# Replacing repeated waits on the constants semaphore in the layer-norm statistics and the token-kernel group loop with engine instructions

A Trainium2 kernel in raw Bass, reviewed for correctness before it was run.

## The reference

~~~python
import numpy as np
import jax
import jax.numpy as jnp
def _softmax(x, axis=-1):
    return jax.nn.softmax(x, axis=axis)
def _gelu(x):
    return jax.nn.gelu(x, approximate=True)
def _silu(x):
    return jax.nn.silu(x)
def _sigmoid(x):
    return jax.nn.sigmoid(x)
def _layernorm(x, axis=-1, eps=1e-05):
    m = jnp.mean(x, axis=axis, keepdims=True)
    v = jnp.var(x, axis=axis, keepdims=True)
    return (x - m) / jnp.sqrt(v + eps)
def _scatter_add(tgt, idx, src, axis=0):
    return tgt.at[idx].add(src)
def _segment_sum(src, seg, n):
    return jax.ops.segment_sum(src, seg, n)
kernel_name = 'mk_early_fusion_embed_d1_tok_img4096_r4_28623c'
def setup_inputs(seed: int=0):
    np.random.seed(seed)
    _w = jnp.asarray
    def _rec_inputs():
        import jax
        import jax.numpy as jnp
        _rk = jax.random.key(seed)
        x = -0.00348982 + 0.707501 * jax.random.normal(jax.random.fold_in(_rk, 1), (8, 128, 64, 2), jnp.float32)
        x_txt = jax.random.randint(jax.random.fold_in(_rk, 51), (8, 512), 0, 64, jnp.int32)
        return (x, x_txt)
    x, x_txt = _rec_inputs()
    def _L0_tok_setup():
        import jax, jax.numpy as jnp
        import numpy as np
        H, N, S, CH, LEN = (128, 64, 128, 1, 1024)
        def _s4d_kernel(log_dt, C, B, inv_A_real, A_imag, L):
            dt = jnp.exp(log_dt)
            Cc = C[..., 0] + 1j * C[..., 1]
            Bc = B[..., 0] + 1j * B[..., 1]
            A = -jnp.exp(inv_A_real) + 1j * A_imag
            rep = H // A.shape[0]
            A = jnp.tile(A, (rep, 1))
            Bc = jnp.tile(Bc, (rep, 1))
            dtA = A * dt[:, None]
            Cc = Bc[None, :, :] * Cc
            Cc = Cc * (jnp.exp(dtA) - 1.0) / A
            ell = jnp.arange(L, dtype=jnp.float32)
            V = jnp.exp(dtA[:, :, None] * ell)
            K = 2.0 * jnp.einsum('chn,hnl->chl', Cc, V).real
            return K.astype(jnp.float32)
        key = jax.random.key(seed)
        k1, k2 = jax.random.split(key, 2)
        log_dt = jax.random.uniform(k1, (H,), minval=float(np.log(0.001)), maxval=float(np.log(0.1))).astype(jnp.float32)
        inv_A_real = jnp.full((S, N), float(np.log(0.5)), dtype=jnp.float32)
        A_imag = jnp.tile((np.pi * jnp.arange(N, dtype=jnp.float32))[None, :], (S, 1))
        B = jnp.stack([jnp.ones((S, N), jnp.float32), jnp.zeros((S, N), jnp.float32)], axis=-1)
        C = (jax.random.normal(k2, (CH, H, N, 2)) * 0.5 ** 0.5).astype(jnp.float32)
        return {'log_dt': log_dt, 'C': C, 'B': B, 'inv_A_real': inv_A_real, 'A_imag': A_imag, 'L': LEN}
    _L0_tok_all = _L0_tok_setup()
    _L0_tok_in = {k: v for k, v in _L0_tok_all.items() if k in ('log_dt', 'B', 'inv_A_real', 'A_imag')}
    del _L0_tok_all
    def _L0_txt_setup():
        import jax, jax.numpy as jnp
        import numpy as np
        VOCAB = 64
        HDC_DIM = 1024
        DECAY = 0.95
        B, T = (8, 512)
        def _encode_trigrams(char_codebook, idx):
            chars = char_codebook[idx]
            chars_m1 = jnp.roll(chars, 1, axis=1).at[:, 0, :].set(0.0)
            chars_m2 = jnp.roll(chars, 2, axis=1).at[:, :2, :].set(0.0)
            trigrams = chars * jnp.roll(chars_m1, 1, axis=-1) * jnp.roll(chars_m2, 2, axis=-1)
            return 0.7 * trigrams + 0.3 * chars
        def _decay_matrix(T, dtype):
            i = jnp.arange(T)
            diffs = (i[:, None] - i[None, :]).astype(dtype)
            m = jnp.where(diffs >= 0, jnp.asarray(DECAY, dtype) ** diffs, 0.0)
            return m / jnp.sum(m, axis=-1, keepdims=True)
        key = jax.random.key(seed)
        k_cb, k_idx = jax.random.split(key)
        cb = jnp.sign(jax.random.normal(k_cb, (VOCAB, HDC_DIM), dtype=jnp.float32))
        cb = jnp.where(cb == 0, 1.0, cb)
        idx = jax.random.randint(k_idx, (B, T), 0, VOCAB)
        return {'char_codebook': cb, 'idx': idx}
    _L0_txt_all = _L0_txt_setup()
    _L0_txt_in = {k: v for k, v in _L0_txt_all.items() if k in ('char_codebook',)}
    del _L0_txt_all
    def _L0_attn_setup():
        import jax, jax.numpy as jnp
        import numpy as np
        BLOCK_H = 32
        BLOCK_W = 32
        N_FEAT = 1024
        K_FEAT = 1024
        key = jax.random.key(seed)
        k1, k2, k3 = jax.random.split(key, 3)
        data = jax.random.normal(k1, (4, 256, K_FEAT), dtype=jnp.float32)
        weight = jax.random.normal(k2, (N_FEAT, K_FEAT), dtype=jnp.float32) * 0.02
        nb, kb = (N_FEAT // BLOCK_H, K_FEAT // BLOCK_W)
        block_pattern = jax.random.randint(k3, (nb, kb), 0, 2, dtype=jnp.int32)
        mask = jnp.repeat(jnp.repeat(block_pattern, BLOCK_H, axis=0), BLOCK_W, axis=1)
        return {'data': data, 'weight': weight, 'mask': mask}
    _L0_attn_all = _L0_attn_setup()
    _L0_attn_in = {k: v for k, v in _L0_attn_all.items() if k in ('weight', 'mask')}
    del _L0_attn_all
    def _L0_ffn_setup():
        import jax, jax.numpy as jnp
        import numpy as np
        B, S = (4, 512)
        IN, OUT = (1024, 1024)
        SPARSITY = 0.05
        ALPHA = 1.0
        def _dequant(base_packed, scales):
            low = base_packed & 15
            high = base_packed >> 4 & 15
            offs = jnp.stack([low, high], axis=-1).reshape(base_packed.shape[0], -1)
            return (offs.astype(jnp.float32) - 8.0) * scales
        key = jax.random.key(seed)
        k1, k2, k3, k4, k5 = jax.random.split(key, 5)
        x = jax.random.normal(k1, (B, S, IN), dtype=jnp.float32)
        base_packed = jax.random.randint(k2, (OUT, IN // 2), 0, 64, dtype=jnp.int32)
        scales = jax.random.uniform(k3, (OUT, 1), dtype=jnp.float32, minval=0.001, maxval=0.02)
        mask = jax.random.bernoulli(k4, SPARSITY, (OUT, IN))
        w_ortho = jax.random.normal(k5, (OUT, IN), dtype=jnp.float32) * 0.01 * mask
        return {'x': x, 'base_packed': base_packed, 'scales': scales, 'w_ortho': w_ortho}
    _L0_ffn_all = _L0_ffn_setup()
    _L0_ffn_in = {k: v for k, v in _L0_ffn_all.items() if k in ('base_packed', 'scales', 'w_ortho')}
    del _L0_ffn_all
    return {'x': x, 'x_txt': x_txt, 'L0_tok_log_dt': _L0_tok_in['log_dt'], 'L0_tok_B': _L0_tok_in['B'], 'L0_tok_inv_A_real': _L0_tok_in['inv_A_real'], 'L0_tok_A_imag': _L0_tok_in['A_imag'], 'L0_txt_char_codebook': _L0_txt_in['char_codebook'], 'L0_attn_weight': _L0_attn_in['weight'], 'L0_attn_mask': _L0_attn_in['mask'], 'L0_ffn_base_packed': _L0_ffn_in['base_packed'], 'L0_ffn_scales': _L0_ffn_in['scales'], 'L0_ffn_w_ortho': _L0_ffn_in['w_ortho']}
def reference(x, x_txt, L0_tok_log_dt, L0_tok_B, L0_tok_inv_A_real, L0_tok_A_imag, L0_txt_char_codebook, L0_attn_weight, L0_attn_mask, L0_ffn_base_packed, L0_ffn_scales, L0_ffn_w_ortho):
    import jax
    import jax.numpy as jnp
    def _L0_tok_ref(log_dt, C, B, inv_A_real, A_imag, L):
        import jax, jax.numpy as jnp
        import numpy as np
        H, N, S, CH, LEN = (128, 64, 128, 1, 1024)
        def _s4d_kernel(log_dt, C, B, inv_A_real, A_imag, L):
            dt = jnp.exp(log_dt)
            Cc = C[..., 0] + 1j * C[..., 1]
            Bc = B[..., 0] + 1j * B[..., 1]
            A = -jnp.exp(inv_A_real) + 1j * A_imag
            rep = H // A.shape[0]
            A = jnp.tile(A, (rep, 1))
            Bc = jnp.tile(Bc, (rep, 1))
            dtA = A * dt[:, None]
            Cc = Bc[None, :, :] * Cc
            Cc = Cc * (jnp.exp(dtA) - 1.0) / A
            ell = jnp.arange(L, dtype=jnp.float32)
            V = jnp.exp(dtA[:, :, None] * ell)
            K = 2.0 * jnp.einsum('chn,hnl->chl', Cc, V).real
            return K.astype(jnp.float32)
        return _s4d_kernel(log_dt, C, B, inv_A_real, A_imag, L)
    def _L0_txt_ref(char_codebook, idx):
        import jax, jax.numpy as jnp
        import numpy as np
        VOCAB = 64
        HDC_DIM = 1024
        DECAY = 0.95
        B, T = (8, 512)
        def _encode_trigrams(char_codebook, idx):
            chars = char_codebook[idx]
            chars_m1 = jnp.roll(chars, 1, axis=1).at[:, 0, :].set(0.0)
            chars_m2 = jnp.roll(chars, 2, axis=1).at[:, :2, :].set(0.0)
            trigrams = chars * jnp.roll(chars_m1, 1, axis=-1) * jnp.roll(chars_m2, 2, axis=-1)
            return 0.7 * trigrams + 0.3 * chars
        def _decay_matrix(T, dtype):
            i = jnp.arange(T)
            diffs = (i[:, None] - i[None, :]).astype(dtype)
            m = jnp.where(diffs >= 0, jnp.asarray(DECAY, dtype) ** diffs, 0.0)
            return m / jnp.sum(m, axis=-1, keepdims=True)
        hdc = _encode_trigrams(char_codebook, idx)
        M = _decay_matrix(hdc.shape[1], hdc.dtype)
        return jnp.einsum('ts,bsd->btd', M, hdc)
    def _L0_attn_ref(data, weight, mask):
        import jax, jax.numpy as jnp
        import numpy as np
        BLOCK_H = 32
        BLOCK_W = 32
        N_FEAT = 1024
        K_FEAT = 1024
        N, K = weight.shape
        nb, kb = (N // BLOCK_H, K // BLOCK_W)
        block_mask = mask.reshape(nb, BLOCK_H, kb, BLOCK_W).astype(jnp.float32).sum(axis=(1, 3)) > 0
        elem_mask = jnp.repeat(jnp.repeat(block_mask, BLOCK_H, axis=0), BLOCK_W, axis=1)
        w_masked = weight * elem_mask.astype(weight.dtype)
        out = jnp.einsum('bsk,nk->bsn', data, w_masked)
        return out
    def _L0_ffn_ref(x, base_packed, scales, w_ortho):
        import jax, jax.numpy as jnp
        import numpy as np
        B, S = (4, 512)
        IN, OUT = (1024, 1024)
        SPARSITY = 0.05
        ALPHA = 1.0
        def _dequant(base_packed, scales):
            low = base_packed & 15
            high = base_packed >> 4 & 15
            offs = jnp.stack([low, high], axis=-1).reshape(base_packed.shape[0], -1)
            return (offs.astype(jnp.float32) - 8.0) * scales
        w = _dequant(base_packed, scales) + ALPHA * w_ortho
        return jnp.einsum('bsi,oi->bso', x, w)
    h = _L0_tok_ref(L0_tok_log_dt, x, L0_tok_B, L0_tok_inv_A_real, L0_tok_A_imag, 1024)
    h = jnp.concatenate([h, _L0_txt_ref(L0_txt_char_codebook, x_txt)], axis=1)
    h = h + _L0_attn_ref(_layernorm(h, axis=-1), L0_attn_weight, L0_attn_mask)
    h = h + _L0_ffn_ref(_layernorm(h, axis=-1), L0_ffn_base_packed, L0_ffn_scales, L0_ffn_w_ortho)
    return h
_drawn_inputs = setup_inputs
def setup_inputs(seed=0):
    import zlib
    import numpy as np
    out = dict(_drawn_inputs(seed))
    spreads = {'L0_tok_inv_A_real': (-0.6931471824645996, 0.2)}
    factors = {}
    for name, (base, spread) in spreads.items():
        noise = np.random.default_rng([zlib.crc32(name.encode()), seed]).standard_normal(out[name].shape)
        drawn = base * np.exp(spread * noise) if base else spread * noise
        out[name] = jnp.asarray(drawn.astype(out[name].dtype))
    for name, factor in factors.items():
        out[name] = (out[name] * factor).astype(out[name].dtype)
    return out
~~~

## The kernel before

This version passed the check below.

Parts that the change does not touch are left out, as marked.

~~~python
from contextlib import ExitStack
import concourse.bass as bass
from concourse import mybir
ALU = mybir.AluOpType
ACT = mybir.ActivationFunctionType
AX = mybir.AxisListType
F32 = mybir.dt.float32
F16 = mybir.dt.float16
I32 = mybir.dt.int32
P = 128
EPS = 1e-5
DECAY = 0.95
TOP = float(2 ** 15)
ZS = 1024.0
EXPONENT = 0x7F800000
MAGIC = 12582912.0
LOG2E = 1.4426950408889634
LN2_HI, LN2_LO = 0.693359375, -2.12194440e-4
INV_2PI = 0.15915494309189535
PI2_A = 6.28125
PI2_B = round((6.283185307179586 - PI2_A) * 2 ** 21) / 2 ** 21
PI2_C = 6.283185307179586 - PI2_A - PI2_B
PI_DOWN = 3.1415925
RSQRT = 1597463007.0
EXP_POLY = [1 / 5040, 1 / 720, 1 / 120, 1 / 24, 1 / 6, 0.5, 1.0, 1.0]
def fusion_kernel(nc, x, x_txt, log_dt, B, inv_A_real, A_imag, codebook, weight, mask,
                  packed, scales, ortho, out):
    CH, H, N, _ = x.shape
    NB, T = x_txt.shape
    V, D = codebook.shape
    KT = D // P
    HD = D // 2
    TILES = T // P
    CW = 2 * P
    H2 = H // 2
    HG = 8
    GROUPS = H2 // HG
    LOGS = 10
    CONSTS = 12
    LA = 7
    assert D == 1024 and V == 64 and 2 * V == P and N == 64 and H == P
    assert TILES == 4 and CH % 4 == 0 and GROUPS == NB == 8
    with ExitStack() as ctx:
        def sb(name, shape, dt):
            return ctx.enter_context(nc.sbuf_tensor(name, shape, dt))
        def ps(name, shape, dt):
            return ctx.enter_context(nc.psum_tensor(name, shape, dt))
        def sem(name):
            return ctx.enter_context(nc.semaphore(name))
# ... lines 50 to 53 left out
        s_lo = [sb(f"s_lo{n}", [P, KT, CW], F16) for n in range(2)]
        tok = sb("tok", [P, KT, CH, H], F32)
        hrow = [sb(f"hrow{n}", [P, D], F32) for n in range(TILES)]
        z = sb("z", [P, D], F32)
        z_hi = sb("z_hi", [P, KT, P], F16)
        z_lo = sb("z_lo", [P, KT, P], F16)
        ident = sb("ident", [P, P], F32)
        ones = sb("ones", [P, P], F32)
        blocks = sb("blocks", [P, P], F32)
        decay = sb("decay", [P, CW], F32)
# ... lines 64 to 87 left out
        mv = [sb(f"mv{n}", [P, 2], F32) for n in range(2)]
        ln = [sb(f"ln{n}", [P, 8], F32) for n in range(2)]
        U = sb("U", [P, HG, 2, P], F32)
        Ut = sb("Ut", [P, HG, 2, P // 2], F32)
        Y = sb("Y", [P, HG, 2, KT, CH], F32)
        Yb = sb("Yb", [P, HG, 2, 2, KT * CH], F32)
        C = sb("C", [P, CH, 2, H2], F32)
        ein = sb("ein", [P, 2, H2], F32)
        prm = sb("prm", [P, 3, H2], F32)
        zg = sb("zg", [P, 2, LOGS, HG], F32)
        zp = sb("zp", [P, 2, LOGS, H2], F32)
        psT = ps("psT", [P, 2, HD], F32)
        psA = ps("psA", [P, 2, HD], F32)
# ... lines 101 to 112 left out
        MB = 3
# ... lines 114 to 117 left out
        x_nat = U[0:H2, :, :, :].rearrange("p a b c -> p (a b c)")
        ai_nat = Yb[0:H2, 0, :, :, :].rearrange("p a b c -> p (a b c)")
        b_nat = Yb[0:H2, 1, :, :, :].rearrange("p a b c -> p (a b c)")
        NT = LOGS * H2
        uf = U[:, :, :, :].rearrange("p a b c -> p (a b c)")
        yf = Yb[:, :, :, :, :].rearrange("p a b c d -> p (a b c d)")
        tmp = [uf[:, n * NT:(n + 1) * NT] for n in range(3)] + [yf[:, n * NT:(n + 1) * NT] for n in range(3)]
        ld_cb, ld_pk, ld_sc, ld_tok, ld_x = (sem(n) for n in ("ld_cb", "ld_pk", "ld_sc", "ld_tok", "ld_x"))
# ... lines 126 to 129 left out
        stored = [sem(f"stored{n}") for n in range(TILES)]
        consts = sem("consts")
        dstep = sem("dstep")
        col_ready, row_laid, top_ready, top_spread = (
# ... lines 134 to 157 left out
        LNS, LN_VAR, LN_OUT = 8, 3, 8
# ... lines 159 to 165 left out
        NBT = NB + CH // TILES
# ... lines 167 to 190 left out
        def _(sp):
# ... lines 192 to 201 left out
            for hh in range(2):
# ... lines 203 to 207 left out
                sp.dma_start(ein[hh * N:(hh + 1) * N, 0, :],
                             log_dt[hh * H2:(hh + 1) * H2].rearrange("(a h) -> a h", a=1).broadcast_to([N, H2]))\
                    .then_inc(ld_tok, 16)
                sp.dma_start(x_nat.rearrange("p (c q) -> p c q", c=CH)[:, :, hh * P:(hh + 1) * P],
                             x[:, hh * H2:(hh + 1) * H2, :, :].rearrange("c h n r -> h c (n r)"))\
                    .then_inc(ld_x, 16)
# ... lines 214 to 248 left out
        def _(pe):
            def spread_max(n, col):
                pe.wait_ge(col_ready, n)
                pe.matmul(psA[0:1, 0, 0:P], col, ident[:, :], start=True, stop=True).then_inc(row_laid, 1)
                pe.wait_ge(top_ready, n)
                pe.matmul(psA[:, 1, 0:1], ones[0:1, :], one_max[0:1, 0:1], start=True, stop=True)\
                    .then_inc(top_spread, 1)
            def gather(q, d, par):
# ... lines 257 to 311 left out
            def token_group(g):
                pe.wait_ge(uy_ready, g + 1)
                for u in range(HG):
                    for ri in range(2):
                        mm = pe.matmul(psT[:, u // 4, (u % 4) * P:(u % 4 + 1) * P], U[:, u, ri, :],
                                       Yb[:, u, ri, :, :].rearrange("p a b -> p (a b)"),
                                       start=(ri == 0), stop=(ri == 1))
                    if u % 4 == 3:
                        mm.then_inc(kmm_done, 1)
            def turn_weights(l, nat):
# ... lines 322 to 328 left out
                pe.wait_ge(w_lo[l], 2 * KT)
            pe.wait_ge(consts, CONSTS)
            spread_max(1, cs[:, 0:1])
            pe.wait_ge(sig_ready, 1)
# ... lines 333 to 345 left out
            for half in range(2):
                for m in range(CH):
                    c, ri = half * (CH // 2) + m // 2, m % 2
                    src = x_nat.rearrange("p (c m r) -> p c m r", c=CH, r=2)[:, c, :, ri]
                    mm = pe.transpose((psT if half == 0 else psB)[:, 1, m * H2:(m + 1) * H2], src, small)
                mm.then_inc(tok_turned, 1)
# ... lines 352 to 405 left out
        def _(act):
# ... lines 407 to 442 left out
            def tile(g, j):
# ... lines 444 to 462 left out
                def std(l):
                    act.wait_ge(ln_step[l], LNS * i + LN_VAR)
                    act.activation(ln[l][:, 5:6], mv[l][:, 1:2], ACT.Sqrt, bias=eps[:, :])\
                        .then_inc(std_ready[l], 1)
                for h in range(2):
# ... lines 468 to 490 left out
                after(act, t2_done, 2 * i)
                act.activation(z[:, :], hrow[j][:, :], ACT.Identity, bias=ln[1][:, 4:5],
                               scale=ln[1][:, 3:4]).then_inc(z_ready, 1)
                slot_in(3)
                slot_out(3)
                group = group_of(g, j)
                if group is not None:
                    for b in range(2):
                        act.wait_ge(kmm_done, 2 * group + b + 1)
                        first = HG * group + 4 * b
                        act.activation(
                            tok_heads[:, :, :, bass.ds(first, 4)].rearrange("p m a u -> p u a m"),
# ... lines 503 to 524 left out
        def _(dve):
# ... lines 526 to 543 left out
                                       ALU.mult, ALU.add))
                link(dve.tensor_scalar(w[:, 6:7], w[:, 5:6], TOP / 2, None, ALU.mult))
                power_of_two(w[:, 1:2], w[:, 6:7])
                link(dve.reciprocal(w[:, 2:3], w[:, 1:2]))
                if l == 1:
                    link(dve.tensor_scalar(w[:, 7:8], w[:, 2:3], 1.0 / ZS, None, ALU.mult))
            def weights_low(l, w):
                for m in range(2 * KT):
                    k, half = m // 2, m % 2
                    dve.wait_ge(w_hi[l], m + 1)
                    part = slice(half * HD, (half + 1) * HD)
                    dve.scalar_tensor_tensor(out=w[1][:, k, part], in0=turn_bank(m), scalar=ws[l][:, 1:2],
                                             in1=w[0][:, k, part], op0=ALU.mult, op1=ALU.subtract)\
                        .then_inc(w_lo[l], 1)
            def one_hot(q, par):
                cols = CW if par == 0 else CW + 2
                loaded = 16 * (q // 2 + 1) if isinstance(q, int) else 16 * batch_of[0]
                dve.wait_ge(ld_idx[par], loaded)
                after(dve, c0_done, KT * (q - 1))
                dve.tensor_scalar(hot[par][:, CW + 2 - cols:CW + 2], idx[par][:, :], pidf[:, 0:1], None,
                                  ALU.is_equal).then_inc(hot_ready, 1)
            batch_of = [None]
            def encode(q, d, par, i):
                n = KT * q + d
                dve.wait_ge(c1_ready, n + 1)
                dve.tensor_tensor(prod[:, :], c1s[:, :], psG[:, 0, CW:2 * CW], ALU.mult).then_inc(prod_ready, 1)
                dve.wait_ge(prod_ready, n + 1)
                dve.wait_ge(c0_done, n + 1)
                dve.scalar_tensor_tensor(out=enc[:, :], in0=prod[:, :], scalar=cs[:, 9:10], in1=psG[:, 1, 0:CW],
                                         op0=ALU.add, op1=ALU.mult).then_inc(enc_ready, 1)
                dve.wait_ge(enc_ready, n + 1)
                if i is not None and d % 4 == 0:
                    after(dve, l1_done, 2 * i)
                if par == 1:
                    dve.wait_ge(scanned, n - KT + 1)
                dve.tensor_tensor_scan(s32[par][:, d, :], decay[:, :], enc[:, :],
                                       0.0 if par == 0 else s32[0][:, d, CW - 1:CW],
                                       ALU.mult, ALU.add).then_inc(scanned, 1)
            def low(n, par, d):
                dve.wait_ge(hi_ready, n + 1)
                dve.tensor_tensor(s_lo[par][:, d, :], s32[par][:, d, :], s_hi[par][:, d, :], ALU.subtract)\
                    .then_inc(lo_ready, 1)
            dve.wait_ge(ld_cb, 32)
            dve.tensor_reduce(cs[:, 0:1], cb_nat[:, :], AX.X, ALU.max, apply_absolute_value=True)\
                .then_inc(col_ready, 1)
            dve.wait_ge(consts, CONSTS)
            link(dve.tensor_tensor_scan(sig[:, HD:HD + CW], decay[:, :], sig[:, 0:CW], 0.0, ALU.mult, ALU.add))
            dve.tensor_tensor_scan(sig[:, HD + CW:D], decay[:, :], sig[:, CW:HD], sig[:, HD + CW - 1:HD + CW],
                                   ALU.mult, ALU.add).then_inc(sig_ready, 1)
            dve.wait_ge(consts, CONSTS)
            for par in range(2):
                link(dve.memset(hot[par][:, 0:2], 0.0))
            one_hot(0, 0)
            spread_max(1)
            link(dve.tensor_scalar(cs[:, 1:2], psA[:, 1, 0:1], 1e-30, None, ALU.max))
            link(dve.reciprocal(cs[:, 2:3], cs[:, 1:2]))
            link(dve.tensor_scalar(cs[:, 4:5], cs[:, 2:3], TOP, None, ALU.mult))
            power_of_two(cs[:, 3:4], cs[:, 4:5])
            link(dve.reciprocal(cs[:, 5:6], cs[:, 3:4]))
            cb_scale_steps = steps[0]
            link(dve.tensor_scalar(cs[:, 6:7], cs[:, 1:2], cs[:, 1:2], 0.7, ALU.mult, ALU.mult))
            link(dve.tensor_scalar(cs[:, 6:7], cs[:, 6:7], 0.3, cs[:, 1:2], ALU.add, ALU.mult))
            link(dve.reciprocal(cs[:, 7:8], cs[:, 6:7]))
            link(dve.tensor_scalar(cs[:, 7:8], cs[:, 7:8], TOP * (1 - DECAY), None, ALU.mult))
            power_of_two(cs[:, 7:8], cs[:, 7:8])
            link(dve.tensor_tensor(cs[:, 10:11], cs[:, 7:8], cs[:, 5:6], ALU.mult))
            link(dve.tensor_scalar(cs[:, 9:10], cs[:, 10:11], 0.3, None, ALU.mult))
            link(dve.tensor_scalar(cs[:, 11:12], cs[:, 10:11], cs[:, 5:6], 0.7, ALU.mult, ALU.mult))
            dve.tensor_tensor(cs[:, 8:9], cs[:, 11:12], cs[:, 5:6], ALU.mult).then_inc(cb_scaled, 1)
            for n, (to, of) in enumerate(((slice(2, D + 2), slice(0, D)), (slice(0, 2), slice(D - 2, D)))):
                dve.wait_ge(cb_hi, n + 1)
                dve.scalar_tensor_tensor(out=cb[V:P, to], in0=cb_nat[V:P, of], scalar=cs[V:P, 3:4],
                                         in1=cb[V:P, to], op0=ALU.mult, op1=ALU.subtract).then_inc(cb_ready, 1)
            dve.wait_ge(sig_turned, 1)
            link(dve.tensor_scalar(rowscale[:, 0:TILES], psB[:, 0, :].rearrange("p (j t) -> p j t", j=TILES)[:, :, 0],
                                   cs[:, 7:8], None, ALU.mult))
            dve.reciprocal(rowscale[:, 0:TILES], rowscale[:, 0:TILES]).then_inc(sig_read, 1)
            for r in range(KT):
                dve.wait_ge(ld_mk[r % MB], 16 * (r // MB + 1))
                after(dve, mask_spread, r - 1)
                dve.tensor_reduce(mred[:, r % 2, :], mk[r % MB].rearrange("p (b w) -> p b w", w=32), AX.X,
                                  ALU.add).then_inc(mask_summed, 1)
                encode(0, r, 0, None)
                dve.wait_ge(mask_spread, r + 1)
                after(dve, masked, r - 1)
                dve.tensor_scalar(bmask[:, r % 2, :], psT[:, r % 2, 0:32], 0.0, None, ALU.is_gt)\
                    .then_inc(mask_read, 1)
                dve.wait_ge(mask_read, r + 1)
                dve.wait_ge(ld_w[r], 16)
                wr = w1_nat[:, r, :].rearrange("p (b w) -> p b w", w=32)
                dve.scalar_tensor_tensor(out=wr, in0=wr, scalar=1.0,
                                         in1=bmask[:, r % 2, :].unsqueeze(2).to_broadcast([P, 32, 32]),
                                         op0=ALU.mult, op1=ALU.mult, accum_out=sums[:, r:r + 1])\
                    .then_inc(masked, 1)
                dve.wait_ge(masked, r + 1)
                dve.tensor_scalar(nmean[:, r:r + 1], sums[:, r:r + 1], -1.0 / D, None, ALU.mult)\
                    .then_inc(mean_ready, 1)
                low(r, 0, r)
            dve.wait_ge(w1_squared, KT)
            dve.tensor_reduce(ws[0][:, 0:1], squares[:, 0, :], AX.X, ALU.max).then_inc(col_ready, 1)
            weight_scale(0)
            dve.wait_ge(sig_read, 1)
            dve.tensor_scalar(rowcoef[:, 0:TILES], rowscale[:, 0:TILES], ws[0][:, 2:3], None, ALU.mult)\
                .then_inc(w_scaled[0], 1)
            dve.wait_ge(ld_sc, 16)
            dve.tensor_scalar(sc8[:, 1, :], sc8[:, 0, :], -8.0, None, ALU.mult).then_inc(nibbles, 1)
            dve.wait_ge(ld_pk, 16)
            dve.tensor_scalar(w2lo_i, w2hi_i, 15, None, ALU.bitwise_and).then_inc(nibbles, 1)
            dve.wait_ge(nibbles, 2)
            dve.tensor_scalar(w2hi_i, w2hi_i, 4, 15, ALU.logical_shift_right, ALU.bitwise_and).then_inc(nibbles, 1)
            weights_low(0, w1)
            def normalise(l, i, scale_col):
                w, s, base = ln[l], ln_step[l], LNS * i
                dve.wait_ge(std_ready[l], i + 1)
                if l == 1:
                    after(dve, z_ready, i)
                dve.reciprocal(w[:, 1:2], w[:, 5:6]).then_inc(s, 1)
                dve.wait_ge(s, base + 5)
                dve.scalar_tensor_tensor(out=w[:, 2:3], in0=w[:, 1:2], scalar=w[:, 1:2], in1=w[:, 0:1],
                                         op0=ALU.mult, op1=ALU.mult).then_inc(s, 1)
                dve.wait_ge(s, base + 6)
                dve.scalar_tensor_tensor(out=w[:, 3:4], in0=w[:, 2:3], scalar=1.5, in1=w[:, 1:2],
                                         op0=ALU.add, op1=ALU.mult).then_inc(s, 1)
                dve.wait_ge(s, base + 7)
                if l == 0:
                    dve.tensor_tensor(w[:, 4:5], w[:, 3:4], scale_col, ALU.mult).then_inc(s, 1)
                else:
                    dve.scalar_tensor_tensor(out=w[:, 4:5], in0=w[:, 3:4], scalar=-1.0, in1=mv[1][:, 0:1],
                                             op0=ALU.mult, op1=ALU.mult).then_inc(s, 1)
            def statistics(l, i, j, ready):
                s, base = ln_step[l], LNS * i
                for h in range(2):
                    dve.wait_ge(ready, 2 * i + h + 1)
                    dve.bn_stats(bn[l][:, h, :], hrow[j][:, h * HD:(h + 1) * HD]).then_inc(s, 1)
                dve.wait_ge(s, base + 2)
                dve.wait_ge(consts, CONSTS)
                dve.bn_aggr(mv[l][:, :], bn[l][:, :, :].rearrange("p a b -> p (a b)")).then_inc(s, 1)
                dve.wait_ge(s, base + 3)
                dve.tensor_scalar(ln[l][:, 0:1], mv[l][:, 1:2], EPS, -0.5, ALU.add, ALU.mult).then_inc(s, 1)
            def finish(i, j, h):
                dve.wait_ge(l2_done, 2 * i + h + 1)
                part = hrow[j][:, h * HD:(h + 1) * HD]
                dve.scalar_tensor_tensor(out=part, in0=psB[:, h, :], scalar=ws[1][:, 7:8], in1=part,
                                         op0=ALU.mult, op1=ALU.add).then_inc(out_ready, 1)
            def z_low(i):
                for b in range(2):
                    dve.wait_ge(zhi_ready, 2 * i + b + 1)
                    part = slice(4 * b, 4 * b + 4)
                    dve.scalar_tensor_tensor(out=z_lo[:, part, :].rearrange("p a b -> p (a b)"), in0=psT[:, b, :],
                                             scalar=ZS, in1=z_hi[:, part, :].rearrange("p a b -> p (a b)"),
                                             op0=ALU.mult, op1=ALU.subtract).then_inc(zlo_ready, 1)
            def tile(g, j):
                i, q, kind = TILES * g + j, 2 * g + j // 2, makes(g, j)
                text, par = text_batch(g), (j // 2 + 1) % 2
                first = isinstance(g, int) and g == 0
                batch_of[0] = g + 1 + j // 2
                def slot_in(s):
                    if kind == "text":
                        encode(q + 1, 4 * (j % 2) + s, par, i)
                def slot_out(s):
                    if kind is not None:
                        low(KT * (q + 1) + 4 * (j % 2) + s, par, 4 * (j % 2) + s)
                def residual(h):
                    dve.wait_ge(l1_done, 2 * i + h + 1)
                    part = hrow[j][:, h * HD:(h + 1) * HD]
                    dve.scalar_tensor_tensor(out=part, in0=psA[:, h, :], scalar=ln[0][:, 4:5], in1=part,
                                             op0=ALU.mult, op1=ALU.add).then_inc(h1_ready, 1)
                if not first or j >= 2:
                    finish(i - 2, (j + 2) % 4, 1)
                if kind == "text" and j % 2 == 0:
                    one_hot(q + 1, par)
                statistics(0, i, j, hrow_ready)
                slot_in(0)
                col = j if text else TILES
                normalise(0, i, rowcoef[:, col:col + 1])
                slot_out(0)
                dve.wait_ge(ln_step[0], LNS * i + LN_OUT)
                residual(0)
                if not first or j >= 1:
                    z_low(i - 1)
                slot_in(1)
                slot_out(1)
                residual(1)
                statistics(1, i, j, h1_ready)
                if first and j == 1:
                    dve.wait_ge(w2_squared, KT)
                    dve.tensor_reduce(ws[1][:, 0:1], squares[:, 1, :], AX.X, ALU.max).then_inc(col_ready, 1)
                    weight_scale(1)
                    dve.tensor_copy(ws[1][:, 3:4], ws[1][:, 2:3]).then_inc(w_scaled[1], 1)
                    weights_low(1, w2)
                slot_in(2)
                normalise(1, i, None)
                slot_out(2)
                if not first or j >= 1:
                    finish(i - 1, (j + 3) % 4, 0)
                slot_in(3)
                slot_out(3)
                group = group_of(g, j)
                if group is not None:
                    dve.wait_ge(tok_ready, 2 * group + 2)
                    dve.tensor_reduce(kmax[:, bass.ds(group, 1)], tok_heads[:, :, :, bass.ds(HG * group, HG)],
                                      AX.XYZ, ALU.max, apply_absolute_value=True).then_inc(kmax_ready, 1)
                if isinstance(g, int) and (g, j) == (NB - 1, 1):
                    dve.wait_ge(kmax_ready, GROUPS)
                    dve.tensor_reduce(ks[:, 0:1], kmax[:, :], AX.X, ALU.max).then_inc(col_ready, 1)
                    spread_max(4)
                    link(dve.tensor_scalar(ks[:, 2:3], psA[:, 1, 0:1], 1e-30, None, ALU.max))
                    link(dve.reciprocal(ks[:, 3:4], ks[:, 2:3]))
                    link(dve.tensor_scalar(ks[:, 3:4], ks[:, 3:4], TOP, None, ALU.mult))
                    power_of_two(ks[:, 1:2], ks[:, 3:4])
                    link(dve.reciprocal(rowscale[:, TILES:TILES + 1], ks[:, 1:2]))
                    dve.tensor_tensor(rowcoef[:, TILES:TILES + 1], rowscale[:, TILES:TILES + 1], ws[0][:, 2:3],
                                      ALU.mult).then_inc(tok_scaled, 1)
            def invert_norm():
                dve.wait_ge(base_ready, 1)
                dve.reciprocal(norm[:, :], norm[:, :]).then_inc(norm_ready, 1)
            dve_tile = tile
            def tile_and_norm(g, j):
                dve_tile(g, j)
                if isinstance(g, int) and (g, j) == (0, 0):
                    invert_norm()
            whole(dve, tile_and_norm)
            last = TILES * NBT - 1
            finish(last - 1, 2, 1)
            z_low(last)
            finish(last, 3, 0)
            finish(last, 3, 1)
        @block.gpsimd
        def _(pool):
            made = [0]
            def const(ins):
                made[0] += 1
                ins.then_inc(consts, 1)
                pool.wait_ge(consts, made[0])
            const(pool.memset(ident[:, :], 0.0))
            const(pool.affine_select(out=ident[:, :], in_=ident[:, :], compare_op=ALU.not_equal, fill=1.0, base=0,
                                     pattern=[[-1, P]], channel_multiplier=1))
            const(pool.memset(decay[:, :], DECAY))
            const(pool.memset(sig[:, 0:HD], 1.0))
            const(pool.memset(ones[:, :], 1.0))
            const(pool.memset(eps[:, :], EPS))
            for half in range(2):
                const(pool.iota(pid[half * V:(half + 1) * V, :], pattern=[[0, 1]], base=0, channel_multiplier=1))
            const(pool.tensor_copy(pidf[:, :], pid[:, :]))
            const(pool.memset(blocks[:, :], 1.0))
            const(pool.affine_select(out=blocks[:, :].rearrange("p (a b) -> p a b", b=32),
                                     in_=blocks[:, :].rearrange("p (a b) -> p a b", b=32), compare_op=ALU.is_ge,
                                     fill=0.0, base=0, pattern=[[-32, 4], [0, 32]], channel_multiplier=1))
            const(pool.affine_select(out=blocks[:, :].rearrange("p (a b) -> p a b", b=32),
                                     in_=blocks[:, :].rearrange("p (a b) -> p a b", b=32), compare_op=ALU.is_ge,
                                     fill=0.0, base=31, pattern=[[32, 4], [0, 32]], channel_multiplier=-1))
            assert made[0] == CONSTS
            count = [0]
            def link(ins):
                count[0] = count[0] + 1
                ins.then_inc(pool_step, 1)
                pool.wait_ge(pool_step, count[0])
            def ts(out, in_, s1, op0, s2=None, op1=ALU.bypass):
                link(pool.tensor_scalar(out, in_, s1, s2, op0, op1) if s2 is not None
                     else pool.tensor_scalar(out, in_, s1, None, op0))
            def tt(out, a, b, op):
                link(pool.tensor_tensor(out, a, b, op))
            def exp(dst, src, k, r, p):
                ts(src, src, 87.0, ALU.min, -87.0, ALU.max)
                ts(k, src, LOG2E, ALU.mult, MAGIC, ALU.add)
                ts(k, k, -MAGIC, ALU.add)
                ts(r, k, -LN2_HI, ALU.mult)
                tt(r, r, src, ALU.add)
                ts(p, k, -LN2_LO, ALU.mult)
                tt(r, r, p, ALU.add)
                ts(p, r, EXP_POLY[0], ALU.mult, EXP_POLY[1], ALU.add)
                for c in EXP_POLY[2:]:
                    tt(p, p, r, ALU.mult)
                    ts(p, p, c, ALU.add)
                ts(k.bitcast(I32), k, 127.0, ALU.add, float(2 ** 23), ALU.mult)
                tt(dst, p, k, ALU.mult)
            pool.wait_ge(tok_taken, 3)
            flat = ein[:, :, :].rearrange("p a b -> p (a b)")
            exp(flat, flat, tmp[0][:, 0:2 * H2], tmp[1][:, 0:2 * H2], tmp[2][:, 0:2 * H2])
            dt_, ea, ai = ein[:, 0, :], ein[:, 1, :], prm[:, 0, :]
            q3 = tmp[0].rearrange("p (j h) -> p j h", j=LOGS)
            x3 = tmp[3].rearrange("p (j h) -> p j h", j=LOGS)
            tt(q3[:, 0, :], ai, dt_, ALU.mult)
            tt(x3[:, 0, :], ea, dt_, ALU.mult)
            ts(x3[:, 0, :], x3[:, 0, :], -1.0, ALU.mult)
            for l in range(1, LOGS):
                ts(q3[:, l, :], q3[:, l - 1, :], 2.0, ALU.mult)
                ts(x3[:, l, :], x3[:, l - 1, :], 2.0, ALU.mult)
            ts(tmp[1], tmp[0], INV_2PI, ALU.mult, MAGIC, ALU.add)
            ts(tmp[1], tmp[1], -MAGIC, ALU.add)
            for part in (PI2_A, PI2_B, PI2_C):
                ts(tmp[2], tmp[1], -part, ALU.mult)
                tt(tmp[0], tmp[0], tmp[2], ALU.add)
            ts(tmp[0], tmp[0], PI_DOWN, ALU.min, -PI_DOWN, ALU.max)
            exp(tmp[5], tmp[3], tmp[1], tmp[2], tmp[4])
            tt(norm[:, :], ea, ea, ALU.mult)
            tt(tmp[1][:, 0:H2], ai, ai, ALU.mult)
            pool.tensor_tensor(norm[:, :], norm[:, :], tmp[1][:, 0:H2], ALU.add).then_inc(base_ready, 1)
            for r in range(KT):
                pool.wait_ge(dequant, 2 * r + 2)
                pool.wait_ge(ld_or[r], 16)
                pair = w2_nat(r).rearrange("p (m b) -> p m b", b=2)
                pool.tensor_tensor(pair[:, :, 0], pair[:, :, 0], w2lo_f[:, r * HD:(r + 1) * HD], ALU.add)
                pool.tensor_tensor(pair[:, :, 1], pair[:, :, 1], w2hi_f[:, r * HD:(r + 1) * HD], ALU.add)\
                    .then_inc(w2_built, 1)
            pool.wait_ge(sines, 1)
            zr, zi = (zp[:, n, :, :].rearrange("p a b -> p (a b)") for n in range(2))
            tt(tmp[4], tmp[4], tmp[4], ALU.mult)
            ts(tmp[4], tmp[4], -2.0, ALU.mult, 1.0, ALU.add)
            tt(zr, tmp[4], tmp[5], ALU.mult)
            tt(zi, tmp[3], tmp[5], ALU.mult)
            br, bi = prm[:, 1, :], prm[:, 2, :]
            er, gr, gi, t0, t1 = (tmp[0][:, n * H2:(n + 1) * H2] for n in range(5))
            fr, fi = (tmp[1][:, n * H2:(n + 1) * H2] for n in range(2))
            ts(er, zp[:, 0, 0, :], -1.0, ALU.add)
            ei = zp[:, 1, 0, :]
            tt(t0, er, ea, ALU.mult)
            tt(t1, ei, ai, ALU.mult)
            tt(fr, t1, t0, ALU.subtract)
            tt(t0, er, ai, ALU.mult)
            tt(t1, ei, ea, ALU.mult)
            tt(fi, t0, t1, ALU.add)
            pool.wait_ge(norm_ready, 1)
            tt(fr, fr, norm[:, :], ALU.mult)
            tt(fi, fi, norm[:, :], ALU.mult)
            ts(fr, fr, 2.0, ALU.mult)
            ts(fi, fi, -2.0, ALU.mult)
            tt(t0, fr, br, ALU.mult)
            tt(t1, fi, bi, ALU.mult)
            tt(gr, t0, t1, ALU.subtract)
            tt(t0, fr, bi, ALU.mult)
            tt(t1, fi, br, ALU.mult)
            tt(gi, t0, t1, ALU.add)
            cr, ci = C[:, :, 0, :], C[:, :, 1, :]
            grb, gib = (v.unsqueeze(1).to_broadcast([P, CH, H2]) for v in (gr, gi))
            a0, a1, a2, a3 = (tmp[n][:, 0:CH * H2].rearrange("p (c h) -> p c h", c=CH) for n in (2, 3, 4, 5))
            tt(a0, cr, grb, ALU.mult)
            tt(a1, ci, gib, ALU.mult)
            tt(a2, cr, gib, ALU.mult)
            tt(a3, ci, grb, ALU.mult)
            tt(cr, a0, a1, ALU.subtract)
            tt(a2, a2, a3, ALU.add)
            ts(ci, a2, -1.0, ALU.mult)
            link(pool.memset(yf, 0.0))
            link(pool.memset(U[:, :, 0, 0:1], 1.0))
            link(pool.memset(U[:, :, 1, 0:1], 0.0))
            pool.wait_ge(w2_squared, KT)
            done = count[0]
            GSTEPS = 4 + 4 * LA + 4 * (LOGS - LA) + 1
            def group(g):
                at = [0]
                def signal(ins):
                    at[0] += 1
                    ins.then_inc(pool_step, 1)
                def step(ins):
                    signal(ins)
                    pool.wait_ge(pool_step, done + GSTEPS * g + at[0])
                after(pool, kmm_done, 2 * g)
                pool.wait_ge(consts, CONSTS)
                heads = bass.ds(HG * g, HG)
                for ri in range(2):
                    signal(pool.tensor_copy(zg[:, ri, :, :], zp[:, ri, :, heads]))
                    signal(pool.tensor_copy(Y[:, :, ri, 0, :].rearrange("p h c -> p c h"), C[:, :, ri, heads]))
                pool.wait_ge(pool_step, done + GSTEPS * g + at[0])
                def double(t, src, dst, scratch, l, w, conj):
                    shape = [P, HG, 2, w]
                    zr_, zi_ = (zg[:, n, l, :].unsqueeze(2).unsqueeze(3).to_broadcast(shape) for n in range(2))
                    step(pool.tensor_tensor(dst, src, zr_, ALU.mult))
                    step(pool.tensor_tensor(scratch, src, zi_, ALU.mult))
                    step(pool.tensor_tensor(dst[:, :, 0, :], dst[:, :, 0, :], scratch[:, :, 1, :],
                                            ALU.add if conj else ALU.subtract))
                    step(pool.tensor_tensor(dst[:, :, 1, :], dst[:, :, 1, :], scratch[:, :, 0, :],
                                            ALU.subtract if conj else ALU.add))
                for l in range(LA):
                    w = 2 ** l
                    double(U, U[:, :, :, 0:w], U[:, :, :, w:2 * w], Ut[:, :, :, 0:w], l, w, False)
                y4 = Y[:, :, :, :, :].rearrange("p h r b c -> p h r (b c)")
                for l in range(LA, LOGS):
                    w = CH * 2 ** (l - LA)
                    double(Y, y4[:, :, :, 0:w], y4[:, :, :, w:2 * w], Ut[:, :, :, 0:w], l, w, True)
                pool.wait_ge(consts, CONSTS)
                signal(pool.tensor_copy(Yb[0:N, :, :, 0, :], y4[0:N, :, :, :]))
                pool.tensor_copy(Yb[N:P, :, :, 1, :], y4[N:P, :, :, :]).then_inc(uy_ready, 1)
                assert at[0] == GSTEPS
            group(0)
            with pool.Fori(1, GROUPS) as g:
                group(g)
_INS = ["x", "x_txt", "L0_tok_log_dt", "L0_tok_B", "L0_tok_inv_A_real", "L0_tok_A_imag", "L0_txt_char_codebook",
        "L0_attn_weight", "L0_attn_mask", "L0_ffn_base_packed", "L0_ffn_scales", "L0_ffn_w_ortho"]
def kernel(**inputs):
    import numpy as _np
    import concourse.bacc as _bacc
    from concourse import mybir as _mybir
    from concourse.bass_utils import run_bass_kernel_spmd as _run
    nc = _bacc.Bacc("TRN2", target_bir_lowering=False, num_devices=1)
    arrays, args = {}, []
    for name in _INS:
        a = _np.ascontiguousarray(inputs[name])
        arrays[f"in_{name}"] = a
        args.append(nc.dram_tensor(f"in_{name}", a.shape, _mybir.dt.from_np(a.dtype), kind="ExternalInput").ap())
    heads, times, features = inputs["x"].shape[1], inputs["x_txt"].shape[1], inputs["L0_attn_weight"].shape[0]
    shape = (inputs["x"].shape[0], heads + times, features)
    args.append(nc.dram_tensor("out", shape, _mybir.dt.float32, kind="ExternalOutput").ap())
    fusion_kernel(nc, *args)
    r = _run(nc, [arrays], core_ids=[0])
    return r.results[0]["out"]
~~~

## The change

The inner code of the layer-norm statistics on VectorE and of the token groups on GpSimd no longer repeats the wait on `consts`. An ordinary engine instruction now follows each wait whose value depends on the loop counter. In the statistics this is a one-column memset into a spare column of `ln`. In the token groups, the copies of `zp` into `zg` and of the lower half of `y4` into `Yb` become multiplications by `ones`, which give the same values and the same semaphore counts.

~~~diff
--- before.py
+++ after.py
@@ -675,9 +675,9 @@
                 for h in range(2):
                     dve.wait_ge(ready, 2 * i + h + 1)
                     dve.bn_stats(bn[l][:, h, :], hrow[j][:, h * HD:(h + 1) * HD]).then_inc(s, 1)
                 dve.wait_ge(s, base + 2)
-                dve.wait_ge(consts, CONSTS)
+                dve.memset(ln[l][:, 6:7], 0.0)
                 dve.bn_aggr(mv[l][:, :], bn[l][:, :, :].rearrange("p a b -> p (a b)")).then_inc(s, 1)
                 dve.wait_ge(s, base + 3)
                 dve.tensor_scalar(ln[l][:, 0:1], mv[l][:, 1:2], EPS, -0.5, ALU.add, ALU.mult).then_inc(s, 1)
             def finish(i, j, h):
@@ -898,12 +898,12 @@
                 def step(ins):
                     signal(ins)
                     pool.wait_ge(pool_step, done + GSTEPS * g + at[0])
                 after(pool, kmm_done, 2 * g)
-                pool.wait_ge(consts, CONSTS)
                 heads = bass.ds(HG * g, HG)
                 for ri in range(2):
-                    signal(pool.tensor_copy(zg[:, ri, :, :], zp[:, ri, :, heads]))
+                    signal(pool.tensor_tensor(zg[:, ri, :, :], zp[:, ri, :, heads],
+                                              ones[:, 0:LOGS * HG].rearrange("p (a b) -> p a b", a=LOGS), ALU.mult))
                     signal(pool.tensor_copy(Y[:, :, ri, 0, :].rearrange("p h c -> p c h"), C[:, :, ri, heads]))
                 pool.wait_ge(pool_step, done + GSTEPS * g + at[0])
                 def double(t, src, dst, scratch, l, w, conj):
                     shape = [P, HG, 2, w]
@@ -920,10 +920,10 @@
                 y4 = Y[:, :, :, :, :].rearrange("p h r b c -> p h r (b c)")
                 for l in range(LA, LOGS):
                     w = CH * 2 ** (l - LA)
                     double(Y, y4[:, :, :, 0:w], y4[:, :, :, w:2 * w], Ut[:, :, :, 0:w], l, w, True)
-                pool.wait_ge(consts, CONSTS)
-                signal(pool.tensor_copy(Yb[0:N, :, :, 0, :], y4[0:N, :, :, :]))
+                one = ones[0:N, 0:KT * CH].unsqueeze(1).unsqueeze(2).to_broadcast([N, HG, 2, KT * CH])
+                signal(pool.tensor_tensor(Yb[0:N, :, :, 0, :], y4[0:N, :, :, :], one, ALU.mult))
                 pool.tensor_copy(Yb[N:P, :, :, 1, :], y4[N:P, :, :, :]).then_inc(uy_ready, 1)
                 assert at[0] == GSTEPS
             group(0)
             with pool.Fori(1, GROUPS) as g:
~~~

## The check

The check is the build for the chip, then a run in the instruction-level simulator with its race detector on. The run must end, and the outputs must be finite and agree with the reference within bounds. The ways it can end:

A. it passes
B. a data race: two accesses to the same memory (SBUF, PSUM or DRAM) that nothing orders, a PSUM bank conflict among them
C. a semaphore race: a wait that different increments can meet, or an increment or clear that is not ordered with a wait and can change what the wait sees
D. deadlock or hang: instructions wait on each other for ever, whether the build finds the cycle, the simulator stops, or the run times out
E. NaN or inf turns up in an output or on the way
F. wrong values: finite, but they differ from the reference by more than the check allows
G. a read of memory that was never written or still holds another tile's data, or an access out of bounds
H. the build refuses the kernel: no space, an operand or instruction that the hardware rules do not allow, or a check of the builder such as low-precision accumulation
I. the chip stops the program with an error

## The review, before the run

**What the removed waits ordered.** `consts` is raised only by GpSimd's `const()`, which itself runs `pool.wait_ge(consts, made[0])` after each of the twelve instructions. GpSimd has therefore already seen 12 before `group` runs. VectorE runs `dve.wait_ge(consts, CONSTS)` twice in its prologue, before any `statistics` call. None of the three removed waits was the first on its engine, so no ordering is lost.

**`ones` as a new operand.** It is written once, by `const(pool.memset(ones[:, :], 1.0))`, over the whole [128, 128]. That write is waited for on the same engine. The visible users only read it, for example PE with `ones[0:1, :]`. A write to it in an omitted line would be a problem, but its name and role make that unlikely.

**Shapes.**
- `zg[:, ri, :, :]` is [128, 10, 8] and `zp[:, ri, :, heads]` is [128, 10, 8]. `ones[:, 0:80]` split with a=10 is also [128, 10, 8], and 80 fits in 128 columns.
- `one` starts from `ones[0:64, 0:64]`, since KT·CH = 8·8 = 64. It becomes [64, 1, 1, 64] and is broadcast to [64, 8, 2, 64].
- `Yb[0:N, :, :, 0, :]` and `y4[0:N, :, :, :]` are both [64, 8, 2, 64].
- The output has free steps 256, 128 and 1. Every operand has three free dimensions at most, the same form that `double` already passes to `tensor_tensor` with its broadcast `zr_`.
- All operands of the second product start at partition 0 and are fp32.

**Numerics.** Multiplying a finite fp32 value by 1.0 leaves it unchanged. The half of `Yb` that is not written keeps the zeros from `link(pool.memset(yf, 0.0))`.

**Counts on `pool_step`.** GSTEPS = 4 + 4·7 + 4·3 + 1 = 45. The four opening instructions still signal, the ten `double` calls give forty, and the new product into `Yb` signals once. The assertion `at[0] == GSTEPS` holds, and the waits `done + GSTEPS * g + at[0]` match over group 0 and the seven loop trips.

**Reuse across groups.**
- `zg` is overwritten only after the previous group's `double` steps, and each of those was waited for.
- `Y` and `Yb` are guarded by `after(pool, kmm_done, 2 * g)`. PE raises `kmm_done` only after waiting for `uy_ready`, and `uy_ready` comes from the last GpSimd instruction of the group.
- The product into the lower half of `Yb` completes ahead of that instruction on the same engine. The old copy relied on the same order, as does `pair[:, :, 0]`, which carries no increment at all.

**The new memset.** `ln[l]` has eight columns. The visible code uses 0 to 5: ACT writes 5 and reads 3 and 4, and VectorE uses 0 to 4 and reads 5. Column 6 is touched by nothing visible; `w[:, 6:7]` in the scale code belongs to `ws`, not to `ln`.

The memset carries no increment, so LNS stays 8 per tile: two `bn_stats`, one `bn_aggr`, one `tensor_scalar` and four in `normalise`. `wait_ge(s, base + 2)` still stands ahead of `bn_aggr` in VectorE's in-order stream, so `bn` is complete when it is read.

Two successive memsets of the column are separated by `bn_aggr`'s increment and its wait `base + 3`. The Trainium skill, page "PSUM — Partial Sum Buffer", describes VectorE and GpSimd queues as strict FIFO, which supports reading the later increment this way.

**WAR on `mv[l]`.** `bn_aggr` overwrites what ACT's Sqrt reads. VectorE waited for `std_ready[l]` in the previous `normalise`, and this is unchanged.

**Least trust.** The doubtful places are the instructions that now directly follow a register-valued wait: the memset on VectorE, and on GpSimd the `tensor_tensor` with a register offset in `heads` and the product into `Yb`. Register waits before `tensor_tensor` occur throughout `double`. A register wait with a register offset already occurs in the `kmax` reduction. Only the memset has no visible precedent after such a wait, so a refusal by the builder is the main remaining risk.

Chances: A 86%, B 4%, C 1%, D 2%, E 0.5%, F 1.5%, G 1%, H 3.5%, I 0.5%.

Forecast: A

## The result

The version passed the check.

## An earlier try

An earlier version of this change was refused by the build:

~~~text
AssertionError: tensor_tensor on nc.gpsimd: max with in0 dt.float32, in1 dt.float32 and out dt.float32 has no Pool-engine datapath: with a floating-point out the Pool engine runs only pow, or add, subtract and mult on floating-point inputs (neuron-cc: NCC_IBIR766 "the Pool engine only supports pow/add/subtract/mult for float TensorTensor", or NCC_IXCG966 / NCC_IXCG083 when in0 is a 32- or 64-bit integer); use nc.vector.tensor_tensor
  line 945, in kernel: fusion_kernel(nc, *args)
  line 771, in fusion_kernel: @block.gpsimd
  line 926, in _: group(0)
  line 904, in group: signal(pool.tensor_tensor(zg[:, ri, :, :], zp[:, ri, :, heads], zp[:, ri, :, heads], ALU.max))
~~~

From that version to this one:

~~~diff
--- before.py
+++ after.py
@@ -895,38 +895,40 @@
                 def signal(ins):
                     at[0] += 1
                     ins.then_inc(pool_step, 1)
                 def step(ins):
                     signal(ins)
                     pool.wait_ge(pool_step, done + GSTEPS * g + at[0])
                 after(pool, kmm_done, 2 * g)
                 heads = bass.ds(HG * g, HG)
                 for ri in range(2):
-                    signal(pool.tensor_tensor(zg[:, ri, :, :], zp[:, ri, :, heads], zp[:, ri, :, heads], ALU.max))
+                    signal(pool.tensor_tensor(zg[:, ri, :, :], zp[:, ri, :, heads],
+                                              ones[:, 0:LOGS * HG].rearrange("p (a b) -> p a b", a=LOGS), ALU.mult))
                     signal(pool.tensor_copy(Y[:, :, ri, 0, :].rearrange("p h c -> p c h"), C[:, :, ri, heads]))
                 pool.wait_ge(pool_step, done + GSTEPS * g + at[0])
                 def double(t, src, dst, scratch, l, w, conj):
                     shape = [P, HG, 2, w]
                     zr_, zi_ = (zg[:, n, l, :].unsqueeze(2).unsqueeze(3).to_broadcast(shape) for n in range(2))
                     step(pool.tensor_tensor(dst, src, zr_, ALU.mult))
                     step(pool.tensor_tensor(scratch, src, zi_, ALU.mult))
                     step(pool.tensor_tensor(dst[:, :, 0, :], dst[:, :, 0, :], scratch[:, :, 1, :],
                                             ALU.add if conj else ALU.subtract))
                     step(pool.tensor_tensor(dst[:, :, 1, :], dst[:, :, 1, :], scratch[:, :, 0, :],
                                             ALU.subtract if conj else ALU.add))
                 for l in range(LA):
                     w = 2 ** l
                     double(U, U[:, :, :, 0:w], U[:, :, :, w:2 * w], Ut[:, :, :, 0:w], l, w, False)
                 y4 = Y[:, :, :, :, :].rearrange("p h r b c -> p h r (b c)")
                 for l in range(LA, LOGS):
                     w = CH * 2 ** (l - LA)
                     double(Y, y4[:, :, :, 0:w], y4[:, :, :, w:2 * w], Ut[:, :, :, 0:w], l, w, True)
-                signal(pool.tensor_tensor(Yb[0:N, :, :, 0, :], y4[0:N, :, :, :], y4[0:N, :, :, :], ALU.max))
+                one = ones[0:N, 0:KT * CH].unsqueeze(1).unsqueeze(2).to_broadcast([N, HG, 2, KT * CH])
+                signal(pool.tensor_tensor(Yb[0:N, :, :, 0, :], y4[0:N, :, :, :], one, ALU.mult))
                 pool.tensor_copy(Yb[N:P, :, :, 1, :], y4[N:P, :, :, :]).then_inc(uy_ready, 1)
                 assert at[0] == GSTEPS
             group(0)
             with pool.Fori(1, GROUPS) as g:
                 group(g)
 _INS = ["x", "x_txt", "L0_tok_log_dt", "L0_tok_B", "L0_tok_inv_A_real", "L0_tok_A_imag", "L0_txt_char_codebook",
         "L0_attn_weight", "L0_attn_mask", "L0_ffn_base_packed", "L0_ffn_scales", "L0_ffn_w_ortho"]
 def kernel(**inputs):
     import numpy as _np
~~~

## Which parts matter

Each of these was run through the same check:

- the change without its part at lines 679 to 679 (from `dve.wait_ge(consts, CONSTS)`) of the kernel before: passed the check
- the change without its part at lines 902 to 905 (from `pool.wait_ge(consts, CONSTS)`) of the kernel before: passed the check
- the change without its part at lines 924 to 925 (from `pool.wait_ge(consts, CONSTS)`) of the kernel before: passed the check

## Why

**The removed waits were already satisfied.** `consts` is raised only in `const()`, which also runs `pool.wait_ge(consts, made[0])` after each of its instructions. `assert made[0] == CONSTS` then pins twelve. GpSimd has therefore seen 12 before `group(0)`. VectorE runs `dve.wait_ge(consts, CONSTS)` twice in its prologue, ahead of every `statistics` call. Dropping the three later waits removes no order. The three runs that each put one part back also pass, so restoring any one of the waits makes no difference to the result.

**The operation decides the build.** The earlier try kept a value unchanged by `ALU.max` of a tensor with itself. The build refused it: in `tensor_tensor` with a floating-point output the Pool engine runs only `pow`, or add, subtract and mult on floating-point inputs. The passing version multiplies by `ones`, using the op and dtype that `double` already uses on GpSimd. The refusal came at the `zg` line within `group(0)`. The second `ALU.max`, into `Yb`, was not reached, so its refusal follows from the message's wording and not from a run.

**Operands.** In the code shown, `ones` is written once, by `const(pool.memset(ones[:, :], 1.0))`, and waited for on the same engine. `ones[:, 0:LOGS * HG]` is 80 of 128 columns, reshaped to [128, 10, 8] like `zg[:, ri, :, :]`. `ones[0:N, 0:KT * CH]` is 64 by 64, broadcast to [64, 8, 2, 64] like the `Yb` slice. A product with 1.0 leaves finite fp32 values unchanged.

**Counts on `pool_step`.** Each group makes 4 + 28 + 12 + 1 = 45 signals, which is GSTEPS. Group 0 and the seven trips of `pool.Fori(1, GROUPS)` each advance the semaphore by 45, so the waits `done + GSTEPS * g + at[0]` stay aligned. Had the new product into `Yb` lost its `signal`, `at[0]` would have been 44 and `assert at[0] == GSTEPS` would have stopped the build (not run).

**Counts on `ln_step`.** The memset `dve.memset(ln[l][:, 6:7], 0.0)` carries no increment, so a tile still makes eight: two `bn_stats`, `bn_aggr`, `tensor_scalar` and four in `normalise`. A `.then_inc(s, 1)` on it would have let `dve.wait_ge(s, base + 3)` be met by the two `bn_stats` and the memset, before `bn_aggr` had written `mv[l]`. The later waits would then drift by one per tile (not run).

**Column 6 is spare in the visible code.** ACT writes column 5 and reads columns 3 and 4 of `ln`; VectorE uses 0 to 4 and reads 5. The race detector reported nothing on column 6.

**Reuse of `Yb`.** `after(pool, kmm_done, 2 * g)` holds group g until PE has finished both `kmm_done` increments of every earlier group. PE in turn waits with `pe.wait_ge(uy_ready, g + 1)`. The increment of `uy_ready` sits on the upper-half copy, after the new lower-half product. PE does not wait for the product's own `pool_step` signal. The simulator accepts this order, as it did with the old copy.

**Not settled.** No run drops the waits without the replacement instructions, so nothing shows whether the memset or the products are needed for anything. Every variant of this final form that was run passes.

## On a chip

The lower half of `Yb` reaches PE only through the increment on the next GpSimd instruction, and the Trainium skill's page "GPSIMD Engine Reference" says consecutive Pool instructions are not a barrier between the eight Q7 cores. The page also says that an instruction completes only when all eight cores have signalled, which favours the order used here but does not prove it. No chip run is shown; the old copy had the same shape.

## The review in hindsight

The forecast was right. The deciding step was "None of the three removed waits was the first on its engine, so no ordering is lost", backed by the count of 45 against GSTEPS and of 8 against LNS.

One step was thinner than it read. The review said the lower-half product "completes ahead of that instruction on the same engine" and supported that by the precedents of the old copy and of `pair[:, :, 0]`. That covers the simulator, but the skill's GpSimd page says the cores are not held in step by program order, and the point deserved a sentence.

The review placed the main remaining risk of a build refusal on the memset after a register-valued wait. The build refusal that did occur, in the earlier try, was over the ALU op on GpSimd. The review checked dtype and shape, and cited `double` as precedent for the form of the operands, without saying that the op `ALU.mult` is what makes the instruction legal there.

## What to carry to other kernels

When an instruction on GpSimd is replaced by an equivalent one, check the ALU op against what that engine accepts for the dtype: float `max` in `tensor_tensor` was refused, while `mult` by a tensor of ones built and gave the right values. Before a repeated wait is dropped, find the earlier wait on the same engine and semaphore that already met the same value, and check that nothing lowers the semaphore in between. Then recount each semaphore per trip: an instruction added without an increment leaves the counts alone, and a replaced one must keep the increment it had.
